# Gated recurrence, multi-head attention, two-direction Mamba and mixture-of-experts layer stack

A Trainium2 kernel in raw Bass, and a series of changes to it. Each change is traced through the code, then its result is given.

The kernel runs a recurrent mixing stage and then the stages in `STAGES` on 2048 tokens of width 128; every engine has its own instruction stream, and within a stage cross-engine order comes from counted semaphores. In `attention_stage`, SP loads three-part BF16 copies of queries and keys into the double-buffered `S.qs` and `S.ks`, one group of four heads per buffer half. The tensor engine first forms products for the row maxima in a ring of three PSUM banks, signalled by `ring_full`; the vector engine reduces them and returns the banks through `ring_free`. The negated maxima are split on GpSimd, transposed through the ring and written by `place_max` into rows 72 to 74 of `S.qs`, so that `score` yields shifted products. ScalarE takes the exponential, `weigh` accumulates values and denominators in `o_bank`, and `norm_out` divides and stores into `S.v`.

## The inputs

The reference program's inputs, by name, type and shape:

~~~text
L0_attn_x: float32 [1, 2048, 128]
L0_attn_phazor_init_re: float32 [128]
L0_attn_phazor_init_im: float32 [128]
L0_attn_phazor_angle: float32 [128]
L0_attn_ln_minus_ln_phazor_abs: float32 [128]
L0_attn_last_conv_re: float32 [128]
L0_attn_last_conv_im: float32 [128]
L0_attn_ln_phazor_scale: float32 [128]
L0_ffn_W_r: float32 [128, 128]
L0_ffn_W_k: float32 [128, 128]
L0_ffn_W_v: float32 [128, 128]
L0_ffn_mu_r: float32 [128]
L0_ffn_mu_k: float32 [128]
L1_attn_norm_g: float32 [128]
L1_attn_norm_b: float32 [128]
L1_attn_f_Win: float32 [512, 128]
L1_attn_f_convw: float32 [256, 1, 4]
L1_attn_f_convb: float32 [256]
L1_attn_f_Wx: float32 [40, 256]
L1_attn_f_Wdt: float32 [256, 8]
L1_attn_f_bdt: float32 [256]
L1_attn_f_Alog: float32 [256, 16]
L1_attn_f_D: float32 [256]
L1_attn_f_Wout: float32 [128, 256]
L1_attn_b_Win: float32 [512, 128]
L1_attn_b_convw: float32 [256, 1, 4]
L1_attn_b_convb: float32 [256]
L1_attn_b_Wx: float32 [40, 256]
L1_attn_b_Wdt: float32 [256, 8]
L1_attn_b_bdt: float32 [256]
L1_attn_b_Alog: float32 [256, 16]
L1_attn_b_D: float32 [256]
L1_attn_b_Wout: float32 [128, 256]
L1_ffn_ln1_g: float32 [128]
L1_ffn_ln1_b: float32 [128]
L1_ffn_ln2_g: float32 [128]
L1_ffn_ln2_b: float32 [128]
L1_ffn_wq: float32 [128, 128]
L1_ffn_bq: float32 [128]
L1_ffn_wk: float32 [128, 128]
L1_ffn_bk: float32 [128]
L1_ffn_wv: float32 [128, 128]
L1_ffn_bv: float32 [128]
L1_ffn_wo: float32 [128, 128]
L1_ffn_bo: float32 [128]
L1_ffn_gate_w: float32 [128, 8]
L1_ffn_gate_b: float32 [8]
L1_ffn_w1: float32 [8, 128, 512]
L1_ffn_b1: float32 [8, 512]
L1_ffn_w2: float32 [8, 512, 128]
L1_ffn_b2: float32 [8, 128]
~~~

## The kernel

This version passes the check below. Parts that the changes do not touch are left out, as marked.

~~~python
from contextlib import ExitStack
import numpy as np
import concourse.bass as bass
from concourse import mybir
F32 = mybir.dt.float32
BF16 = mybir.dt.bfloat16
I32 = mybir.dt.int32
ALU = mybir.AluOpType
ACT = mybir.ActivationFunctionType
AX = mybir.AxisListType
P = 128
T = 2048
NT = T // P
CH = 512
NCH = T // CH
TPC = CH // P
EPS = 1e-5
TWO_PI = 2 * np.pi
SIN_SCALE = 6.283185
ROUND = 12582912.0
NH, HD = 16, 8
NE, NF = 8, 512
NFB = NF // P
DI, NS, KC, DR = 256, 16, 4, 8
NB = DI // P
VECS = ["init_re", "init_im", "angle", "lnml", "lc_re", "lc_im", "ln_scale", "mu_r", "mu_k",
# ... lines 27 to 31 left out
VCOL = {n: i for i, n in enumerate(VECS)}
NV = len(VECS)
class Shared:
    def enter_sem(self, nc, name):
        handle = nc.alloc_semaphore(name=name)
# ... lines 37 to 42 left out
def natural(dram):
    return dram.rearrange("o (i p) d -> p (o i) d", p=P)
def layer0_stage(nc, S, dr):
    with ExitStack() as ctx:
        def sb(name, shape, dt=F32):
            return ctx.enter_context(nc.sbuf_tensor(name, shape, dt))
        def sem(name):
            return S.enter_sem(nc, name)
        X = sb("l0_x", [P, NT, P])
        XN = sb("l0_xn", [P, NT, P])
# ... lines 53 to 74 left out
        W = sb("l0_w", [P, 3, P])
# ... lines 76 to 98 left out
        def _(sp):
            sp.dma_start(S.vec[:, :], dr["vecs"]).then_inc(vec_in, 16)
            for q in range(4):
                sp.dma_start(X[:, 4 * q:4 * q + 4, :], natural(dr["x"])[:, 4 * q:4 * q + 4, :]).then_inc(x_in[q], 16)
            sp.dma_start(W[:, :, :], dr["w_mix"].rearrange("m c d -> c m d")).then_inc(w_in, 16)
            sp.wait_ge(w_in, 16)
# ... lines 105 to 157 left out
        def _(dve):
# ... lines 159 to 186 left out
            link(dve.tensor_scalar(p_im[:, :], p_re[:, :], ROUND, -ROUND, ALU.add, ALU.add))
            dve.sem_inc(turn_ready, 1)
            link(dve.tensor_tensor(whole[:, :], p_re[:, :], p_im[:, :], ALU.subtract))
            dve.sem_inc(turn_ready, 1)
            dve.wait_ge(rabs_ready, 1)
            link(dve.tensor_scalar(gate, r_abs, -1.0, 1.0, ALU.mult, ALU.add))
# ... lines 193 to 217 left out
            dve.scalar_tensor_tensor(out=xk[:, :], in0=dx[:, :], scalar=V("mu_k"), in1=x_prev,
                                     op0=ALU.mult, op1=ALU.add).then_inc(mixin_ready, 1)
            dve.tensor_tensor_scan(turns[:, :], r_abs.to_broadcast([P, T]), p_re[:, :], in_re, ALU.mult, ALU.add)
            link(dve.tensor_tensor_scan(whole[:, :], r_abs.to_broadcast([P, T]), p_im[:, :], in_im,
                                        ALU.mult, ALU.add))
            dve.tensor_tensor(p_re[:, :], turns[:, :], cosT[:, :], ALU.mult)
            link(dve.tensor_tensor(p_im[:, :], whole[:, :], sinT[:, :], ALU.mult))
            link(dve.tensor_tensor(s_mix[:, :], p_re[:, :], p_im[:, :], ALU.subtract))
            for c in range(NCH):
                sl = slice(c * CH, (c + 1) * CH)
                dve.wait_ge(val_done, c + 1)
                dve.wait_ge(act_done, 2 * c + 1)
# ... lines 230 to 249 left out
            link(dve.tensor_scalar(w2v[:, :], w2v[:, :], EPS, None, ALU.add))
            dve.sem_inc(w2_ready, 1)
            link(dve.tensor_tensor(S.res[:, :, :], X[:, :, :], S.xn1[:, :, :], ALU.add))
            dve.wait_ge(rstd2_ready, 1)
# ... lines 254 to 256 left out
        def _(pe):
# ... lines 258 to 266 left out
            def value(c):
# ... lines 268 to 270 left out
                pe.matmul(banks[4 + c % 2][:, :], W[:, 2, :], kact[:, c * CH:(c + 1) * CH],
                          start=True, stop=True).then_inc(val_done, 1)
            for c in range(NCH):
                if c >= 2:
                    pe.wait_ge(act_done, 2 * (c - 1))
                pe.matmul(banks[2 * (c % 2)][:, :], W[:, 0, :], xr[:, c * CH:(c + 1) * CH],
                          start=True, stop=True).then_inc(proj_done, 1)
                pe.matmul(banks[2 * (c % 2) + 1][:, :], W[:, 1, :], xk[:, c * CH:(c + 1) * CH],
                          start=True, stop=True).then_inc(proj_done, 1)
                if c >= 1:
                    value(c - 1)
# ... lines 282 to 290 left out
            for c in range(NCH):
# ... lines 292 to 295 left out
                for i in range(TPC):
                    k = TPC - 1 - i
                    mm = pe.matmul(banks[4 + c][:, P * k:P * (k + 1)], XN[:, TPC * c + i, :], S.flip[:, :],
                                   start=True, stop=True)
                mm.then_inc(xh_psum, 1)
NG = 4
HG = NH // NG
DQ = 9 * HD
DM = DQ + 3
VW = 32
def attention_prep_stage(nc, S, dr):
    with ExitStack() as ctx:
        def sb(name, shape, dt=F32):
            return ctx.enter_context(nc.sbuf_tensor(name, shape, dt))
        def sem(name):
            return S.enter_sem(nc, name)
        W = sb("ap_w", [P, 3, P])
# ... lines 313 to 327 left out
        def _(sp):
            for i, n in enumerate(("wq", "wk", "wv")):
                sp.dma_start(W[:, i, :], dr[n]).then_inc(w_in, 16)
            sp.dma_start(bv[:, :], dr["bv"]).then_inc(w_in, 16)
            sp.wait_ge(ones_ready, 1)
            for buf in range(2):
                sp.dma_start(S.ks[DQ:DM, buf, :].rearrange("r (h t) -> r h t", t=T),
                             S.ones[0:3, :].unsqueeze(1).to_broadcast([3, HG, T])).then_inc(ones_in, 16)
            for w in range(2):
                sp.wait_ge(parts_ready, w + 1)
                sp.dma_start(S.qk_dram[w].rearrange("i f t -> f i t"), parts[:, :, :]).then_inc(stored[w], 16)
                sp.wait_ge(stored[w], 16)
            sp.wait_ge(ones_in, 16 * 2)
        @block.gpsimd
        def _(pool):
            pool.memset(S.ones[:, :], 1.0).then_inc(ones_ready, 1)
        @block.scalar
        def _(act):
            for w, bias in enumerate(("bq", "bk")):
                if w:
                    act.wait_ge(parts_ready, w)
                    act.wait_ge(stored[0], 16)
                for c in range(NCH):
                    act.wait_ge(qk_psum, NCH * w + c + 1)
                    act.activation(rem[:, c * CH:(c + 1) * CH], banks[4 * w + c][:, :], ACT.Identity,
                                   bias=V(bias)).then_inc(f_ready, 1)
                act.wait_ge(f_ready, NCH * (w + 1))
                act.activation(parts[:, 0, :], rem[:, :], ACT.Copy).then_inc(hi_ready, 1)
        @block.vector
        def _(dve):
# ... lines 358 to 370 left out
            for c in range(NCH):
                dve.wait_ge(v_psum, c + 1)
                for i in range(TPC):
                    dve.tensor_tensor(S.v[:, :, TPC * c + i, :],
                                      banks[c][:, P * i:P * (i + 1)].rearrange("p (g d) -> p g d", g=NG),
                                      bv[:, :].rearrange("p (g d) -> p g d", g=NG), ALU.add).then_inc(v_ready, 1)
        @block.tensor
        def _(pe):
            pe.wait_ge(w_in, 64)
            pe.wait_ge(hn_ready, 1)
            for w in range(2):
                for c in range(NCH):
                    pe.matmul(banks[4 * w + c][:, :], W[:, w, :], hn[:, c * CH:(c + 1) * CH],
                              start=True, stop=True).then_inc(qk_psum, 1)
            pe.wait_ge(f_ready, NCH)
            for c in range(NCH):
                for i in range(TPC):
                    t = TPC * c + i
                    mm = pe.matmul(banks[c][:, P * i:P * (i + 1)], hn[:, P * t:P * (t + 1)], W[:, 2, :],
                                   start=True, stop=True)
                mm.then_inc(v_psum, 1)
def attention_stage(nc, S, dr):
    with ExitStack() as ctx:
        def sb(name, shape, dt=F32):
            return ctx.enter_context(nc.sbuf_tensor(name, shape, dt))
        def sem(name):
            return S.enter_sem(nc, name)
        NSTEP = NG * NCH
        NU = NSTEP * NT
        JOBS = 2 * TPC * NCH
        LEAD = 10
        ROWS = HG * TPC
        vg = sb("at_vg", [P, 2, NT, HG, VW])
        probs = sb("at_probs", [P, 2, 2, 2 * CH])
        osb = sb("at_osb", [P, CH])
        mpart = sb("at_mpart", [P, 2, HG, TPC, NCH])
        mneg = sb("at_mneg", [P, HG, TPC])
        mrem = sb("at_mrem", [P, HG, TPC])
        m3 = sb("at_m3", [P, HG, 3, TPC], BF16)
        mrow = sb("at_mrow", [3 * ROWS, P], BF16)
        rden = sb("at_rden", [P, TPC, HG])
        s_banks = [[S.banks[0], S.banks[1]], [S.banks[2], S.banks[3]]]
        s_pair = S.sc01, S.sc23
        o_bank, ring = S.banks[4], S.banks[5:8]
        loaded = [[sem(f"at_loaded{g}{jp}") for jp in range(HG // 2)] for g in range(NG)]
        mrow_in = sem("at_mrow_in")
        ring_full, ring_free = sem("at_ring_full"), sem("at_ring_free")
        neg_ready, split, m3_ready = sem("at_neg"), sem("at_split"), sem("at_m3")
        scores, probs_ready, weighed = sem("at_scores"), sem("at_probs_ready"), sem("at_weighed")
        vg_clear, vg_ready = sem("at_vg_clear"), sem("at_vg_ready")
        o_copied, rden_ready = sem("at_o_copied"), sem("at_rden_ready")
        block = ctx.enter_context(nc.Block())
        LOADS = 3 * 2 * 2
        MT_AT, OT_AT = 13, 3
        def head(g, j):
            return slice(j * T, (j + 1) * T)
        class Ring:
            def __init__(self):
                self.used = 0
            def take(self):
                self.used += 1
                return self.used - 1
        def pair_job(n):
            s, m = divmod(n, JOBS)
            jp, rest = divmod(m, TPC * NCH)
            i, kc = divmod(rest, NCH)
            return s, jp, i, kc
        def jobs_beside(u, half):
            n = JOBS + LEAD + 2 * u + half
            return [n] if n < NSTEP * JOBS else []
        rows_at, turned_at, uses = {0: 2 * JOBS + 1}, {}, 2 * (JOBS + LEAD) + 1
        for u in range(NU):
            s, kt = divmod(u, NT)
            uses += 2 * len(jobs_beside(u, 0))
            if s and kt == OT_AT:
                uses += 1
                turned_at[s - 1] = uses
            if s + 1 < NSTEP and kt == MT_AT:
                uses += 1
                rows_at[s + 1] = uses
            uses += 2 * len(jobs_beside(u, 1))
        @block.sync
        def _(sp):
            def load(g, j):
                h, buf = HG * g + j, g % 2
                for i in range(3):
                    rows = slice(3 * HD * i, 3 * HD * (i + 1))
                    sp.dma_start(S.qs[rows, buf, head(g, j)],
                                 S.qk_dram[0][i:i + 1, HD * h:HD * (h + 1), :].to_broadcast([3, HD, T]))\
                        .then_inc(loaded[g][j // 2], 16)
                    sp.dma_start(S.ks[rows, buf, head(g, j)],
                                 S.qk_dram[1][:, HD * h:HD * (h + 1), :]).then_inc(loaded[g][j // 2], 16)
            def place_max(s):
                sp.wait_ge(ring_free, rows_at[s])
                g, c = divmod(s, NCH)
                for j in range(HG):
                    sp.dma_start(S.qs[DQ:DM, g % 2, j * T + c * CH:j * T + (c + 1) * CH]
                                 .rearrange("r (i p) -> r i p", p=P),
                                 mrow[3 * TPC * j:3 * TPC * (j + 1), :]).then_inc(mrow_in, 16)
            for j in range(HG):
                load(0, j)
            place_max(0)
            for j in range(HG):
                load(1, j)
            for s in range(1, NSTEP):
                place_max(s)
                g, c = divmod(s, NCH)
                if 1 <= g < NG - 1 and c < 2:
                    sp.wait_ge(scores, 2 * NT * NCH * g)
                    load(g + 1, 2 * c)
                    load(g + 1, 2 * c + 1)
            sp.wait_ge(mrow_in, 16 * HG * NSTEP)
        @block.gpsimd
        def _(pool):
            pool.memset(vg[:, :, :, :, :], 0.0).then_inc(vg_clear, 1)
            pool.wait_ge(vg_clear, 1)
            pool.memset(vg[:, :, :, :, HD:HD + 1], 1.0).then_inc(vg_clear, 1)
            pool.wait_ge(vg_clear, 2)
            def values(g):
                if g >= 2:
                    pool.wait_ge(weighed, NCH * NT * (g - 1))
                pool.tensor_copy(vg[:, g % 2, :, :, 0:HD],
                                 S.v[:, g, :, :].rearrange("p i (j d) -> p i j d", d=HD)).then_inc(vg_ready, 1)
            def split_max(s):
                pool.wait_ge(neg_ready, s + 1)
                if s:
                    pool.wait_ge(ring_free, rows_at[s - 1])
                pool.tensor_copy(m3[:, :, 0, :], mneg[:, :, :]).then_inc(split, 1)
                pool.wait_ge(split, 3 * s + 1)
                pool.tensor_tensor(mrem[:, :, :], mneg[:, :, :], m3[:, :, 0, :], ALU.subtract).then_inc(split, 1)
                pool.wait_ge(split, 3 * s + 2)
                pool.tensor_copy(m3[:, :, 1, :], mrem[:, :, :]).then_inc(split, 1)
                pool.wait_ge(split, 3 * s + 3)
                pool.tensor_tensor(m3[:, :, 2, :], mrem[:, :, :], m3[:, :, 1, :], ALU.subtract).then_inc(m3_ready, 1)
            values(0)
            values(1)
            for s in range(NSTEP):
                split_max(s)
                g, c = divmod(s, NCH)
                if c == 1 and 1 <= g < NG - 1:
                    values(g + 1)
        @block.scalar
        def _(act):
            for u in range(NU):
                s, kt = divmod(u, NT)
                if u >= 2:
                    act.wait_ge(weighed, u - 1)
                for p in range(2):
                    act.wait_ge(scores, 2 * u + p + 1)
                    act.activation(probs[:, u % 2, p, :], s_pair[p], ACT.Exp, scale=float(HD) ** -0.5).then_inc(probs_ready, 1)
                if s and kt == 0:
                    act.wait_ge(weighed, u)
                    if s >= 2:
                        act.wait_ge(ring_full, turned_at[s - 2])
                    act.activation(osb[:, :], o_bank, ACT.Copy).then_inc(o_copied, 1)
            act.wait_ge(weighed, NU)
            act.wait_ge(ring_full, turned_at[NSTEP - 2])
            act.activation(osb[:, :], o_bank, ACT.Copy).then_inc(o_copied, 1)
        @block.vector
        def _(dve):
            r = Ring()
            def maxima(n):
                s, jp, i, kc = pair_job(n)
                for b in range(2):
                    x = r.take()
                    dve.wait_ge(ring_full, x + 1)
                    if s >= 2 and i == 0 and kc == 0:
                        dve.wait_ge(neg_ready, s - 1)
                    dve.reduce_max(mpart[:, s % 2, 2 * jp + b, i, kc:kc + 1], ring[x % 3], AX.X).then_inc(ring_free, 1)
                if n % JOBS == JOBS - 1:
                    dve.wait_ge(ring_free, r.used)
                    if s:
                        dve.wait_ge(m3_ready, s)
                    dve.tensor_reduce(mneg[:, :, :].rearrange("p j i -> p (j i)"),
                                      mpart[:, s % 2, :, :, :].rearrange("p j i c -> p (j i) c"),
                                      AX.X, ALU.max, negate=True).then_inc(neg_ready, 1)
            def place_rows(s):
                x = r.take()
                dve.wait_ge(ring_full, x + 1)
                if s:
                    dve.wait_ge(mrow_in, 16 * HG * s)
                dve.tensor_copy(mrow[:, :], ring[x % 3].bitcast(BF16)[0:3 * ROWS, 0:P]).then_inc(ring_free, 1)
            def norm_out(s):
                x = r.take()
                g, c = divmod(s, NCH)
                dve.wait_ge(ring_full, x + 1)
                turned = ring[x % 3].rearrange("p (i j c) -> p i j c", i=TPC, c=VW)
                if s:
                    dve.wait_ge(ring_free, turned_at[s - 1])
                dve.reciprocal(rden[:, :, :], turned[:, :, :, HD]).then_inc(rden_ready, 1)
                dve.wait_ge(rden_ready, s + 1)
                dve.tensor_tensor(S.v[:, g, TPC * c:TPC * (c + 1), :].rearrange("p i (j d) -> p i j d", d=HD),
                                  turned[:, :, :, 0:HD], rden[:, :, :].unsqueeze(3).to_broadcast([P, TPC, HG, HD]),
                                  ALU.mult).then_inc(ring_free, 1)
            for n in range(JOBS):
                maxima(n)
            place_rows(0)
            for n in range(JOBS, JOBS + LEAD):
                maxima(n)
            for u in range(NU):
                s, kt = divmod(u, NT)
                for n in jobs_beside(u, 0):
                    maxima(n)
                if s and kt == OT_AT:
                    norm_out(s - 1)
                if s + 1 < NSTEP and kt == MT_AT:
                    place_rows(s + 1)
                for n in jobs_beside(u, 1):
                    maxima(n)
            norm_out(NSTEP - 1)
        @block.tensor
        def _(pe):
            r = Ring()
            def maxima(n):
                s, jp, i, kc = pair_job(n)
                g, c = divmod(s, NCH)
                buf = g % 2
                x, y = r.take(), r.take()
                if c == 0 and i == 0 and kc == 0:
                    pe.wait_ge(loaded[g][jp], 16 * LOADS)
                if x >= 3:
                    pe.wait_ge(ring_free, x - 2)
                q = slice(2 * jp * T + c * CH + i * P, 2 * jp * T + c * CH + (i + 1) * P)
                k = slice(2 * jp * T + kc * CH, 2 * jp * T + (kc + 1) * CH)
                pe.matmul(ring[x % 3], S.qs[0:DQ, buf, q], S.ks[0:DQ, buf, k], start=True, stop=True)\
                    .then_inc(ring_full, 1)
                q = slice((2 * jp + 1) * T + c * CH + i * P, (2 * jp + 1) * T + c * CH + (i + 1) * P)
                k = slice((2 * jp + 1) * T + kc * CH, (2 * jp + 1) * T + (kc + 1) * CH)
                if y >= 3:
                    pe.wait_ge(ring_free, y - 2)
                pe.matmul(ring[y % 3], S.qs[0:DQ, buf, q], S.ks[0:DQ, buf, k], start=True, stop=True)\
                    .then_inc(ring_full, 1)
            def turn_max(s):
                x = r.take()
                pe.wait_ge(m3_ready, s + 1)
                pe.wait_ge(ring_free, x - 2)
                pe.transpose(ring[x % 3].bitcast(BF16)[0:3 * ROWS, 0:P], m3[:, :, :, :].rearrange("p j r i -> p (j r i)"),
                             S.identb[:, :]).then_inc(ring_full, 1)
            def turn_out(s):
                x = r.take()
                pe.wait_ge(o_copied, s + 1)
                pe.wait_ge(ring_free, x - 2)
                for i in range(TPC):
                    mm = pe.transpose(ring[x % 3][:, P * i:P * (i + 1)], osb[:, P * i:P * (i + 1)], S.ident[:, :])
                mm.then_inc(ring_full, 1)
            def score(u, p):
                s, kt = divmod(u, NT)
                g, c = divmod(s, NCH)
                if u:
                    pe.wait_ge(probs_ready, 2 * u + p - 1)
                for b in range(2):
                    j = 2 * p + b
                    mm = pe.matmul(s_banks[p][b], S.ks[0:DM, g % 2, j * T + kt * P:j * T + (kt + 1) * P],
                                   S.qs[0:DM, g % 2, j * T + c * CH:j * T + (c + 1) * CH], start=True, stop=True)
                mm.then_inc(scores, 1)
            def weigh(u):
                s, kt = divmod(u, NT)
                g = s // NCH
                if kt == 0:
                    if s:
                        pe.wait_ge(o_copied, s)
                    pe.wait_ge(vg_ready, g + 1)
                pe.wait_ge(probs_ready, 2 * u + 2)
                for j in range(HG):
                    mm = pe.matmul(o_bank[VW * j:VW * (j + 1), :], vg[:, g % 2, kt, j, :],
                                   probs[:, u % 2, j // 2, CH * (j % 2):CH * (j % 2 + 1)],
                                   start=(kt == 0), stop=(kt == NT - 1), tile_position=(0, VW * j))
                mm.then_inc(weighed, 1)
            for n in range(JOBS):
                maxima(n)
            turn_max(0)
            for n in range(JOBS, JOBS + LEAD):
                maxima(n)
            for u in range(NU):
                s, kt = divmod(u, NT)
                if kt == 0:
                    pe.wait_ge(mrow_in, 16 * HG * (s + 1))
                score(u, 0)
                score(u, 1)
                for n in jobs_beside(u, 0):
                    maxima(n)
                if u:
                    weigh(u - 1)
                if s and kt == OT_AT:
                    turn_out(s - 1)
                if s + 1 < NSTEP and kt == MT_AT:
                    turn_max(s + 1)
                for n in jobs_beside(u, 1):
                    maxima(n)
            weigh(NU - 1)
            turn_out(NSTEP - 1)
def attention_out_stage(nc, S, dr):
    with ExitStack() as ctx:
        def sb(name, shape, dt=F32):
            return ctx.enter_context(nc.sbuf_tensor(name, shape, dt))
        def sem(name):
            return S.enter_sem(nc, name)
        W = sb("ao_w", [P, P])
# ... lines 669 to 677 left out
        def _(sp):
            sp.dma_start(W[:, :], dr["wo"]).then_inc(w_in, 16)
            sp.dma_start(bo[:, :], dr["bo"]).then_inc(w_in, 16)
            sp.wait_ge(w_in, 32)
        @block.scalar
        def _(act):
            for c in range(NCH):
                act.wait_ge(oT_psum, c + 1)
                act.activation(oT[:, c * CH:(c + 1) * CH], banks[c][:, :], ACT.Copy).then_inc(oT_ready, 1)
        @block.tensor
        def _(pe):
            for c in range(NCH):
                pe.wait_ge(nat_ready, c + 1)
                for i in range(TPC):
                    mm = pe.transpose(banks[c][:, P * i:P * (i + 1)], nat[:, TPC * c + i, :], S.ident[:, :])
                mm.then_inc(oT_psum, 1)
            pe.wait_ge(w_in, 32)
            for c in range(NCH):
                pe.wait_ge(oT_ready, c + 1)
                for i in range(TPC):
                    t = TPC * c + i
                    mm = pe.matmul(banks[4 + c][:, P * i:P * (i + 1)], oT[:, P * t:P * (t + 1)], W[:, :],
                                   start=True, stop=True)
                mm.then_inc(proj_done, 1)
        @block.vector
        def _(dve):
            for c in range(NCH):
                tiles = slice(TPC * c, TPC * (c + 1))
                dve.tensor_copy(nat[:, tiles, :].rearrange("p i (g d) -> p g i d", g=NG),
                                S.v[:, :, tiles, :]).then_inc(nat_ready, 1)
            dve.wait_ge(w_in, 32)
            for c in range(NCH):
                x2 = S.xn1[:, TPC * c:TPC * (c + 1), :]
                r = S.res[:, TPC * c:TPC * (c + 1), :]
                dve.wait_ge(proj_done, c + 1)
                dve.tensor_tensor(x2, x2, banks[4 + c][:, :].rearrange("p (i d) -> p i d", d=P), ALU.add).then_inc(dve_c, 1)
                dve.wait_ge(dve_c, 3 * c + 1)
                dve.tensor_tensor(x2, x2, bo[:, :].unsqueeze(1).to_broadcast([P, TPC, P]), ALU.add).then_inc(dve_c, 1)
                dve.wait_ge(dve_c, 3 * c + 2)
                dve.tensor_tensor(r, r, x2, ALU.add).then_inc(dve_c, 1)
def attention(nc, S, dr):
    with ExitStack() as ctx:
        S.qk_dram = [nc.dram_tensor(f"{n}_parts", [3, P, T], BF16).ap() for n in "qk"]
        S.v = ctx.enter_context(nc.sbuf_tensor("at_v", [P, NG, NT, HG * HD], F32))[:, :, :, :]
        S.identb = ctx.enter_context(nc.sbuf_tensor("identb", [P, P], BF16))
        with ExitStack() as big:
            S.qs = big.enter_context(nc.sbuf_tensor("at_qs", [P, 2, HG * T], BF16))
            S.ks = big.enter_context(nc.sbuf_tensor("at_ks", [P, 2, HG * T], BF16))
            with ExitStack() as c2:
                S.ones = c2.enter_context(nc.sbuf_tensor("at_ones", [3, T], BF16))
                attention_prep_stage(nc, S, dr)
                S.end_stage(nc)
            attention_stage(nc, S, dr)
            S.end_stage(nc)
        attention_out_stage(nc, S, dr)
        S.end_stage(nc)
BC = 2 * NS
BC3 = 3 * BC
def mamba_prep_stage(nc, S, dr, d):
    name = "fb"[d]
    with ExitStack() as ctx:
        def sb(n, shape, dt=F32):
            return ctx.enter_context(nc.sbuf_tensor(f"mp{name}_{n}", shape, dt))
        def sem(n):
            return S.enter_sem(nc, f"mp{name}_{n}")
# ... lines 743 to 755 left out
        conv_ready, u_ready = sem("conv"), sem("u_ready")
        xd_psum, hi_ready, dtr_ready, split_done = sem("xd_psum"), sem("hi"), sem("dtr_r"), sem("split")
        dt_psum, relu_ready, soft_ready, aexp_ready = sem("dt_psum"), sem("relu"), sem("soft"), sem("aexp")
        exp_ready = sem("exp_ready")
# ... lines 760 to 763 left out
        def _(sp):
            sp.dma_start(w_in_sb[:, :], dr["w_in"][d]).then_inc(w_load, 16)
            sp.dma_start(w_x[:, :, :], dr["w_x"][d].rearrange("(b p) e -> p b e", p=P)).then_inc(w_load, 16)
            sp.dma_start(w_dt[BC3:BC3 + DR, :], dr["w_dt"][d]).then_inc(w_load, 16)
            sp.wait_ge(w_load, 48)
        @block.gpsimd
        def _(pool):
            pool.memset(up[:, :, 0:KC - 1], 0.0).then_inc(pad_ready, 1)
            if d == 0:
                pool.memset(S.sel[:, :], 0.0).then_inc(pool_c, 1)
                sel = S.sel[:, :].rearrange("k (j m) -> k j m", m=P)
                for r in range(3):
                    pool.wait_ge(pool_c, r + 1)
                    pool.affine_select(out=sel, in_=sel, compare_op=ALU.not_equal, fill=1.0, base=-BC * r,
                                       pattern=[[-1, BC], [0, P]], channel_multiplier=1).then_inc(pool_c, 1)
# ... lines 779 to 808 left out
        def _(dve):
# ... lines 810 to 818 left out
            for b in range(NB):
# ... lines 820 to 823 left out
                for k in range(1, KC):
                    ins = dve.scalar_tensor_tensor(out=acc, in0=up[:, b, k:k + T], scalar=V(f"{name}_convw{b}{k}"),
                                                   in1=acc, op0=ALU.mult, op1=ALU.add)
                    if k < KC - 1:
                        link(ins)
                    else:
                        ins.then_inc(conv_ready, 1)
            dve.wait_ge(hi_ready, 1)
# ... lines 832 to 848 left out
        def _(pe):
            pe.wait_ge(w_load, 48)
            pe.wait_ge(xm_ready, 1)
            for which, done, free in ((0, u_psum, None), (1, z_psum, u_out)):
                for b in range(NB):
                    if free is not None:
                        pe.wait_ge(free, b + 1)
                    for c in range(NCH):
                        col = DI * which + P * b
                        mm = pe.matmul(banks[4 * b + c], w_in_sb[:, col:col + P], xm[:, c * CH:(c + 1) * CH],
                                       start=True, stop=True)
                    mm.then_inc(done, 1)
            pe.wait_ge(z_out, 1)
# ... lines 862 to 869 left out
            for b in range(NB):
                if b:
                    pe.wait_ge(split_done, 1)
                for c in range(NCH):
                    mm = pe.matmul(banks[(4, 0)[b] + c], w_dt[BC3:BC3 + DR, P * b:P * (b + 1)],
                                   dtr[BC3:BC3 + DR, c * CH:(c + 1) * CH], start=True, stop=True)
                mm.then_inc(dt_psum, 1)
def mamba_scan_stage(nc, S, dr, d):
    name = "fb"[d]
    with ExitStack() as ctx:
        def sb(n, shape, dt=F32):
            return ctx.enter_context(nc.sbuf_tensor(f"ms{name}_{n}", shape, dt))
        def sem(n):
            return S.enter_sem(nc, f"ms{name}_{n}")
# ... lines 884 to 890 left out
        NK = NCH * NS
        block = ctx.enter_context(nc.Block())
        def cols(k):
            return slice((k // NS) * CH, (k // NS + 1) * CH)
        @block.scalar
        def _(act):
            for k in range(NK):
                n = k % NS
                for b in range(NB):
                    if k >= 1:
                        act.wait_ge(scanned, NB * (k - 1) + b + 1)
                    act.activation(decay[b], S.dt[:, b, cols(k)], ACT.Exp,
                                   scale=S.aneg[:, NS * b + n:NS * b + n + 1]).then_inc(decay_ready, 1)
                act.wait_ge(c_spread, k + 1)
                if k >= 2:
                    act.wait_ge(weighted, NB * (k - 1))
                act.activation(crow[:, k % 2, :], c_bank[k % 2], ACT.Copy).then_inc(c_copied, 1)
        @block.vector
        def _(dve):
# ... lines 910 to 914 left out
            for k in range(NK):
# ... lines 916 to 919 left out
                dve.tensor_tensor(inject[:, k % 2, :, :], S.dtu[:, :, cols(k)],
                                  b_bank[k % 2].unsqueeze(1).to_broadcast([P, NB, CH]), ALU.mult).then_inc(injected, 1)
                for b in range(NB):
                    dve.wait_ge(decay_ready, NB * k + b + 1)
# ... lines 924 to 927 left out
                    dve.tensor_tensor_scan(S.h[:, b, n, :], decay[b], inject[:, k % 2, b, :],
                                           S.h[:, b, n, CH - 1:CH] if c else 0.0, ALU.mult, ALU.add).then_inc(scanned, 1)
                if c and n == 0:
                    gate(c - 1)
            gate(NCH - 1)
        @block.gpsimd
        def _(pool):
            for k in range(NK):
                pool.wait_ge(c_copied, k + 1)
                if k >= 2:
                    pool.wait_ge(summed, k - 1)
                for b in range(NB):
                    pool.wait_ge(scanned, NB * k + b + 1)
                    pool.tensor_tensor(hc[:, k % 2, b, :], S.h[:, b, k % NS, :], crow[:, k % 2, :],
                                       ALU.mult).then_inc(weighted, 1)
        @block.tensor
        def _(pe):
            def spread(k):
                n = k % NS
                if k >= 2:
                    pe.wait_ge(injected, k - 1)
                pe.matmul(b_bank[k % 2], S.sel[:, P * n:P * (n + 1)], S.bc[:, cols(k)],
                          start=True, stop=True).then_inc(b_spread, 1)
                if k >= 2:
                    pe.wait_ge(c_copied, k - 1)
                pe.matmul(c_bank[k % 2], S.sel[:, P * (NS + n):P * (NS + n + 1)], S.bc[:, cols(k)],
                          start=True, stop=True).then_inc(c_spread, 1)
            spread(0)
            spread(1)
            for k in range(NK):
                c, n = divmod(k, NS)
                if k + 2 < NK:
                    spread(k + 2)
                for b in range(NB):
                    if n == 0:
                        if c:
                            pe.wait_ge(y_free, NB * (c - 1) + b + 1)
                        pe.matmul(y_bank[b], S.diag[:, b, :], S.u[:, b, cols(k)], start=True, stop=False)
                for b in range(NB):
                    pe.wait_ge(weighted, NB * k + b + 1)
                    mm = pe.matmul(y_bank[b], S.ident[:, :], hc[:, k % 2, b, :], start=False, stop=(n == NS - 1))
                mm.then_inc(summed, 1)
def mamba_out_stage(nc, S, dr, d):
    name = "fb"[d]
    with ExitStack() as ctx:
        def sem(n):
            return S.enter_sem(nc, f"mo{name}_{n}")
        w_out = ctx.enter_context(nc.sbuf_tensor(f"mo{name}_w", [P, NB, P], F32))
        nat = ctx.enter_context(nc.sbuf_tensor(f"mo{name}_nat", [P, NCH, CH], F32))
# ... lines 977 to 980 left out
        def _(sp):
            sp.dma_start(w_out[:, :, :], dr["w_out"][d].rearrange("(b p) e -> p b e", p=P)).then_inc(w_load, 16)
            sp.wait_ge(w_load, 16)
        @block.tensor
        def _(pe):
            pe.wait_ge(w_load, 16)
            for c in range(NCH):
                for i in range(TPC):
                    t = TPC * c + i
                    for b in range(NB):
                        mm = pe.matmul(banks[c][:, P * i:P * (i + 1)], S.zs[:, b, P * t:P * (t + 1)], w_out[:, b, :],
                                       start=(b == 0), stop=(b == NB - 1))
                mm.then_inc(out_psum, 1)
            if d:
                for c in range(NCH):
                    pe.wait_ge(nat_ready, c + 1)
                    pe.matmul(banks[4 + c], S.flip[:, :], nat[:, c, :], start=True, stop=True).then_inc(turned, 1)
        @block.scalar
        def _(act):
            if d:
                for c in range(NCH):
                    act.wait_ge(out_psum, c + 1)
                    act.activation(nat[:, c, :], banks[c], ACT.Copy).then_inc(nat_ready, 1)
        @block.vector
        def _(dve):
            for c in range(NCH):
                if d == 0:
                    dve.wait_ge(out_psum, c + 1)
                    r = S.res[:, TPC * c:TPC * (c + 1), :]
                    dve.tensor_tensor(r, r, banks[c].rearrange("p (i d) -> p i d", d=P), ALU.add).then_inc(added, 1)
                else:
                    dve.wait_ge(turned, c + 1)
                    for i in range(TPC):
                        r = S.res[:, NT - 1 - (TPC * c + i), :]
                        dve.tensor_tensor(r, r, banks[4 + c][:, P * i:P * (i + 1)], ALU.add).then_inc(added, 1)
def mamba(nc, S, dr):
    with ExitStack() as ctx:
        def sb(n, shape, dt=F32):
            return ctx.enter_context(nc.sbuf_tensor(f"m_{n}", shape, dt))
# ... lines 1020 to 1024 left out
        for d in range(2):
            mamba_prep_stage(nc, S, dr, d)
            S.end_stage(nc)
            with ExitStack() as c2:
                S.h = c2.enter_context(nc.sbuf_tensor(f"m_h{d}", [P, NB, NS, CH], F32))
# ... lines 1030 to 1033 left out
def moe_prep_stage(nc, S, dr):
    with ExitStack() as ctx:
        def sb(n, shape, dt=F32):
            return ctx.enter_context(nc.sbuf_tensor(f"xp_{n}", shape, dt))
        def sem(n):
            return S.enter_sem(nc, f"xp_{n}")
# ... lines 1040 to 1054 left out
        def _(sp):
            sp.dma_start(gw[:, :], dr["gate_w"]).then_inc(w_load, 16)
            sp.dma_start(gb[:, :], dr["gate_b"]).then_inc(w_load, 16)
            sp.dma_start(b2[:, :], dr["b2"]).then_inc(w_load, 16)
            sp.wait_ge(w_load, 48)
        @block.gpsimd
        def _(pool):
            pool.iota(rank_i[:, :], pattern=[[-1, NE]], base=NE, channel_multiplier=0).then_inc(rank_ready, 1)
        @block.scalar
        def _(act):
            act.wait_ge(var_ready, 1)
            act.activation(lnv[:, :], lnv[:, :], ACT.Ln).then_inc(act_c, 1)
            act.wait_ge(act_c, 1)
            act.activation(rstd[:, :], lnv[:, :], ACT.Exp, scale=-0.5).then_inc(rstd_ready, 1)
            for c in range(NCH):
                act.wait_ge(xn_psum, c + 1)
                act.activation(S.hn2[:, c * CH:(c + 1) * CH], banks[c], ACT.Identity, bias=V("ln2_b"),
                               scale=V("ln2_g")).then_inc(hn_ready, 1)
            for c in range(NCH):
                act.wait_ge(ohT_psum, c + 1)
                act.activation(ohT[:, c * CH:(c + 1) * CH], banks[c][0:NE, :], ACT.Copy).then_inc(ohT_ready, 1)
        @block.vector
        def _(dve):
# ... lines 1078 to 1097 left out
            link(dve.tensor_tensor(lg[:, :, :], banks[4][:, 0:NT * NE].rearrange("p (i e) -> p i e", e=NE),
                                   gb[:, :].unsqueeze(1).to_broadcast([P, NT, NE]), ALU.add))
            link(dve.tensor_reduce(top[:, :], lg[:, :, :], AX.X, ALU.max))
            link(dve.tensor_tensor(pick[:, :, :], lg[:, :, :], top[:, :].unsqueeze(2).to_broadcast([P, NT, NE]),
                                   ALU.is_ge))
            link(dve.tensor_tensor(pick[:, :, :], pick[:, :, :], rank[:, :].unsqueeze(1).to_broadcast([P, NT, NE]),
# ... lines 1104 to 1136 left out
def moe_stage(nc, S, dr):
    with ExitStack() as ctx:
        def sb(n, shape, dt=F32):
            return ctx.enter_context(nc.sbuf_tensor(f"xe_{n}", shape, dt))
        def sem(n):
            return S.enter_sem(nc, f"xe_{n}")
# ... lines 1143 to 1148 left out
        NP = NE // 2
        @block.sync
        def _(sp):
            def load(e, par):
                sp.dma_start(w1[:, par, :], dr["w1"][bass.ds(e, 1)].rearrange("o h f -> h (o f)")).then_inc(w_load[par], 16)
                sp.dma_start(w2[:, par, :, :], dr["w2"][bass.ds(e, 1)].rearrange("o (b p) h -> p (o b) h", p=P))\
                    .then_inc(w_load[par], 16)
                sp.dma_start(b1[:, par, :], dr["b1"][bass.ds(e, 1)].rearrange("o p b -> p (o b)")).then_inc(w_load[par], 16)
            load(0, 0)
            load(1, 1)
            with sp.Fori(0, NP - 1) as ep:
                for par in range(2):
                    sp.wait_ge(y_psum, ep * (2 * NCH) + (NCH * (par + 1) + 2))
                    load(ep * 2 + (2 + par), par)
        @block.scalar
        def _(act):
            with act.Fori(0, NP) as ep:
                for par in range(2):
                    for c in range(NCH):
                        step = NCH * par + c
                        act.wait_ge(y_psum, ep * (2 * NCH) + (step + 1))
                        for f in range(NFB):
                            act.wait_ge(mid_psum, ep * (2 * NCH * NFB) + (NFB * step + f + 1))
                            act.activation(mid[:, c % 2, f, :], banks[f], ACT.Relu,
                                           bias=b1[:, par, f:f + 1]).then_inc(mid_ready, 1)
# ... lines 1174 to 1190 left out
        def _(pe):
            pe.sem_inc(mid_ready, NFB)
            pe.sem_inc(y_psum, 2)
            def hidden(ep, par, c):
                step = NCH * par + c
                for f in range(NFB):
                    pe.wait_ge(mid_ready, ep * (2 * NCH * NFB) + (NFB * step + f + 1))
                    pe.matmul(banks[f], w1[:, par, P * f:P * (f + 1)], S.hn2[:, c * CH:(c + 1) * CH],
                              start=True, stop=True).then_inc(mid_psum, 1)
            def output(ep, par, c):
                step = NCH * par + c
# ... lines 1202 to 1217 left out
def moe(nc, S, dr):
    with ExitStack() as ctx:
        S.hn2 = ctx.enter_context(nc.sbuf_tensor("x_hn2", [P, T], F32))
        S.oh = ctx.enter_context(nc.sbuf_tensor("x_oh", [P, NT, NE], F32))
# ... lines 1222 to 1225 left out
def build(nc, dr, out, upto=9):
    with ExitStack() as ctx:
        S = Shared()
        S.sems = []
        S.ident = ctx.enter_context(nc.sbuf_tensor("ident", [P, P], F32))
        S.flip = ctx.enter_context(nc.sbuf_tensor("flip", [P, P], F32))
        S.vec = ctx.enter_context(nc.sbuf_tensor("vec", [P, NV], F32))
        S.res = ctx.enter_context(nc.sbuf_tensor("res", [P, NT, P], F32))
        S.xn1 = ctx.enter_context(nc.sbuf_tensor("xn1", [P, NT, P], F32))
        S.xh = ctx.enter_context(nc.sbuf_tensor("xh", [P, 2, T], F32))
        psum = ctx.enter_context(nc.psum_tensor("psum", [P, 8 * CH], F32))
# ... lines 1237 to 1243 left out
        with nc.semaphore("out_done") as out_done, nc.Block() as block:
            @block.sync
            def _(sp):
                sp.dma_start(natural(out), S.res[:, :, :]).then_inc(out_done, 16)
                sp.wait_ge(out_done, 16)
STAGES = [attention, mamba, moe]
# ... lines 1250 to 1286 left out
def kernel(**inputs):
# ... lines 1288 to 1291 left out
    dr = {k: nc.dram_tensor(f"in_{k}", v.shape, mybir.dt.from_np(v.dtype), kind="ExternalInput").ap()
          for k, v in arrays.items()}
    out = nc.dram_tensor("out_0", (1, T, P), F32, kind="ExternalOutput").ap()
# ... lines 1295 to 1298 left out
~~~

## The check

Each version is built for the chip and then run in the instruction-level simulator with its race detector on. The run must end, and the outputs must be finite and agree with the reference within bounds. A version can fail by a data race (a PSUM bank conflict among them), a semaphore race, a deadlock, NaN or inf, wrong values, a read of memory that it has not written, or a refusal by the build. The simulator fills memory that was never written with NaN and refuses most reads of bytes that still belong to an earlier tile.

## Change 1, to the kernel above

~~~diff
--- before.py
+++ after.py
@@ -400,6 +400,7 @@
         JOBS = 2 * TPC * NCH
         LEAD = 10
         ROWS = HG * TPC
+        HALF = 8 * HD
         vg = sb("at_vg", [P, 2, NT, HG, VW])
         probs = sb("at_probs", [P, 2, 2, 2 * CH])
         osb = sb("at_osb", [P, CH])
@@ -412,7 +413,7 @@
         s_banks = [[S.banks[0], S.banks[1]], [S.banks[2], S.banks[3]]]
         s_pair = S.sc01, S.sc23
         o_bank, ring = S.banks[4], S.banks[5:8]
-        loaded = [[sem(f"at_loaded{g}{jp}") for jp in range(HG // 2)] for g in range(NG)]
+        loaded = [sem(f"at_loaded{g}") for g in range(NG)]
         mrow_in = sem("at_mrow_in")
         ring_full, ring_free = sem("at_ring_full"), sem("at_ring_free")
         neg_ready, split, m3_ready = sem("at_neg"), sem("at_split"), sem("at_m3")
@@ -420,7 +421,7 @@
         vg_clear, vg_ready = sem("at_vg_clear"), sem("at_vg_ready")
         o_copied, rden_ready = sem("at_o_copied"), sem("at_rden_ready")
         block = ctx.enter_context(nc.Block())
-        LOADS = 3 * 2 * 2
+        LOADS = 3 * (2 * HG + HG)
         MT_AT, OT_AT = 13, 3
         def head(g, j):
             return slice(j * T, (j + 1) * T)
@@ -457,9 +458,18 @@
                     rows = slice(3 * HD * i, 3 * HD * (i + 1))
                     sp.dma_start(S.qs[rows, buf, head(g, j)],
                                  S.qk_dram[0][i:i + 1, HD * h:HD * (h + 1), :].to_broadcast([3, HD, T]))\
-                        .then_inc(loaded[g][j // 2], 16)
+                        .then_inc(loaded[g], 16)
                     sp.dma_start(S.ks[rows, buf, head(g, j)],
-                                 S.qk_dram[1][:, HD * h:HD * (h + 1), :]).then_inc(loaded[g][j // 2], 16)
+                                 S.qk_dram[1][:, HD * h:HD * (h + 1), :]).then_inc(loaded[g], 16)
+                if j % 2:
+                    for i in range(3):
+                        n = 3 if i < 2 else 2
+                        rows = slice(64 + 3 * HD * i, 64 + 3 * HD * i + n * HD)
+                        sp.dma_start(S.qm[rows, buf, head(g, j // 2)],
+                                     S.qk_dram[0][i:i + 1, HD * h:HD * (h + 1), :].to_broadcast([n, HD, T]))\
+                            .then_inc(loaded[g], 16)
+                        sp.dma_start(S.km[rows, buf, head(g, j // 2)],
+                                     S.qk_dram[1][0:n, HD * h:HD * (h + 1), :]).then_inc(loaded[g], 16)
             def place_max(s):
                 sp.wait_ge(ring_free, rows_at[s])
                 g, c = divmod(s, NCH)
@@ -586,19 +596,15 @@
                 g, c = divmod(s, NCH)
                 buf = g % 2
                 x, y = r.take(), r.take()
-                if c == 0 and i == 0 and kc == 0:
-                    pe.wait_ge(loaded[g][jp], 16 * LOADS)
-                if x >= 3:
-                    pe.wait_ge(ring_free, x - 2)
+                if y >= 3:
+                    pe.wait_ge(ring_free, y - 2)
                 q = slice(2 * jp * T + c * CH + i * P, 2 * jp * T + c * CH + (i + 1) * P)
                 k = slice(2 * jp * T + kc * CH, 2 * jp * T + (kc + 1) * CH)
-                pe.matmul(ring[x % 3], S.qs[0:DQ, buf, q], S.ks[0:DQ, buf, k], start=True, stop=True)\
+                pe.matmul(ring[x % 3], S.qs[0:HALF, buf, q], S.ks[0:HALF, buf, k], start=True, stop=True)\
                     .then_inc(ring_full, 1)
-                q = slice((2 * jp + 1) * T + c * CH + i * P, (2 * jp + 1) * T + c * CH + (i + 1) * P)
-                k = slice((2 * jp + 1) * T + kc * CH, (2 * jp + 1) * T + (kc + 1) * CH)
-                if y >= 3:
-                    pe.wait_ge(ring_free, y - 2)
-                pe.matmul(ring[y % 3], S.qs[0:DQ, buf, q], S.ks[0:DQ, buf, k], start=True, stop=True)\
+                q = slice(jp * T + c * CH + i * P, jp * T + c * CH + (i + 1) * P)
+                k = slice(jp * T + kc * CH, jp * T + (kc + 1) * CH)
+                pe.matmul(ring[y % 3], S.qm[64:64 + HALF, buf, q], S.km[64:64 + HALF, buf, k], start=True, stop=True)\
                     .then_inc(ring_full, 1)
             def turn_max(s):
                 x = r.take()
@@ -636,6 +642,7 @@
                                    probs[:, u % 2, j // 2, CH * (j % 2):CH * (j % 2 + 1)],
                                    start=(kt == 0), stop=(kt == NT - 1), tile_position=(0, VW * j))
                 mm.then_inc(weighed, 1)
+            pe.wait_ge(loaded[0], 16 * LOADS)
             for n in range(JOBS):
                 maxima(n)
             turn_max(0)
@@ -723,6 +730,8 @@
         with ExitStack() as big:
             S.qs = big.enter_context(nc.sbuf_tensor("at_qs", [P, 2, HG * T], BF16))
             S.ks = big.enter_context(nc.sbuf_tensor("at_ks", [P, 2, HG * T], BF16))
+            S.qm = big.enter_context(nc.sbuf_tensor("at_qm", [P, 2, HG // 2 * T], BF16))
+            S.km = big.enter_context(nc.sbuf_tensor("at_km", [P, 2, HG // 2 * T], BF16))
             with ExitStack() as c2:
                 S.ones = c2.enter_context(nc.sbuf_tensor("at_ones", [3, T], BF16))
                 attention_prep_stage(nc, S, dr)
~~~

The change moves half of the maxima products onto new buffers `S.qm` and `S.km`, contracts 64 rows, and replaces the per-pair load semaphores by one `loaded[g]` per group. Two things are to be checked: whether every group's first `maxima` on the tensor engine is ordered after that group's loads, and whether `load(g + 1, ...)` overwrites `S.qm` and `S.km` only after their last readers.

`load(g, j)` issues six transfers per head into `S.qs` and `S.ks`, and six more into `S.qm` and `S.km` for odd `j`: 4 × 6 + 2 × 6 = 36 per group, so each `loaded[g]` climbs to 576. The tensor engine's only wait on them is `pe.wait_ge(loaded[0], 16 * LOADS)`. Group 1 starts at job 128, in trip u = 43, behind waits on `ring_free` and `mrow_in`; no engine waits on `loaded[1]`. SP ends on `sp.wait_ge(mrow_in, 16 * HG * NSTEP)`, which counts `place_max` transfers only. The Trainium skill, "DMA: Bandwidth & Descriptors", says that completion is not FIFO per issuing engine, and that count is not a wait for the increments of `loaded[1]`.

Overwriting waits for `scores` at 128g. Group g − 1's last `maxima` is in trip 64g − 22, ahead of `score(64g - 1, 1)`, and matmuls complete in program order, so this place holds.

The missing wait leaves group 1's 36 increments unordered. A reset of `loaded[1]` after the stage can be followed by a late increment: a semaphore race.

Verdict: it fails with a semaphore race.

Result: the version failed with a semaphore race.

~~~text
SemaphoreRace: Pool (I-9213) clears semaphore 101:at_loaded1 from 576 to 0 but is not ordered after these increments of it, which may then land after it:
  SP (I-704) (incremented it to 16)
  SP (I-705) (incremented it to 32)
  SP (I-706) (incremented it to 48)
  SP (I-707) (incremented it to 64)
  SP (I-708) (incremented it to 80)
  SP (I-709) (incremented it to 96)
  SP (I-710) (incremented it to 112)
  SP (I-711) (incremented it to 128)
~~~

## Change 2, to the kernel above

~~~diff
--- before.py
+++ after.py
@@ -400,6 +400,7 @@
         JOBS = 2 * TPC * NCH
         LEAD = 10
         ROWS = HG * TPC
+        HALF = 8 * HD
         vg = sb("at_vg", [P, 2, NT, HG, VW])
         probs = sb("at_probs", [P, 2, 2, 2 * CH])
         osb = sb("at_osb", [P, CH])
@@ -412,7 +413,7 @@
         s_banks = [[S.banks[0], S.banks[1]], [S.banks[2], S.banks[3]]]
         s_pair = S.sc01, S.sc23
         o_bank, ring = S.banks[4], S.banks[5:8]
-        loaded = [[sem(f"at_loaded{g}{jp}") for jp in range(HG // 2)] for g in range(NG)]
+        loaded = [sem(f"at_loaded{g}") for g in range(NG)]
         mrow_in = sem("at_mrow_in")
         ring_full, ring_free = sem("at_ring_full"), sem("at_ring_free")
         neg_ready, split, m3_ready = sem("at_neg"), sem("at_split"), sem("at_m3")
@@ -420,7 +421,7 @@
         vg_clear, vg_ready = sem("at_vg_clear"), sem("at_vg_ready")
         o_copied, rden_ready = sem("at_o_copied"), sem("at_rden_ready")
         block = ctx.enter_context(nc.Block())
-        LOADS = 3 * 2 * 2
+        LOADS = 3 * (2 * HG + HG)
         MT_AT, OT_AT = 13, 3
         def head(g, j):
             return slice(j * T, (j + 1) * T)
@@ -457,9 +458,18 @@
                     rows = slice(3 * HD * i, 3 * HD * (i + 1))
                     sp.dma_start(S.qs[rows, buf, head(g, j)],
                                  S.qk_dram[0][i:i + 1, HD * h:HD * (h + 1), :].to_broadcast([3, HD, T]))\
-                        .then_inc(loaded[g][j // 2], 16)
+                        .then_inc(loaded[g], 16)
                     sp.dma_start(S.ks[rows, buf, head(g, j)],
-                                 S.qk_dram[1][:, HD * h:HD * (h + 1), :]).then_inc(loaded[g][j // 2], 16)
+                                 S.qk_dram[1][:, HD * h:HD * (h + 1), :]).then_inc(loaded[g], 16)
+                if j % 2:
+                    for i in range(3):
+                        n = 3 if i < 2 else 2
+                        rows = slice(64 + 3 * HD * i, 64 + 3 * HD * i + n * HD)
+                        sp.dma_start(S.qm[rows, buf, head(g, j // 2)],
+                                     S.qk_dram[0][i:i + 1, HD * h:HD * (h + 1), :].to_broadcast([n, HD, T]))\
+                            .then_inc(loaded[g], 16)
+                        sp.dma_start(S.km[rows, buf, head(g, j // 2)],
+                                     S.qk_dram[1][0:n, HD * h:HD * (h + 1), :]).then_inc(loaded[g], 16)
             def place_max(s):
                 sp.wait_ge(ring_free, rows_at[s])
                 g, c = divmod(s, NCH)
@@ -586,19 +596,15 @@
                 g, c = divmod(s, NCH)
                 buf = g % 2
                 x, y = r.take(), r.take()
-                if c == 0 and i == 0 and kc == 0:
-                    pe.wait_ge(loaded[g][jp], 16 * LOADS)
-                if x >= 3:
-                    pe.wait_ge(ring_free, x - 2)
+                if y >= 3:
+                    pe.wait_ge(ring_free, y - 2)
                 q = slice(2 * jp * T + c * CH + i * P, 2 * jp * T + c * CH + (i + 1) * P)
                 k = slice(2 * jp * T + kc * CH, 2 * jp * T + (kc + 1) * CH)
-                pe.matmul(ring[x % 3], S.qs[0:DQ, buf, q], S.ks[0:DQ, buf, k], start=True, stop=True)\
+                pe.matmul(ring[x % 3], S.qs[0:HALF, buf, q], S.ks[0:HALF, buf, k], start=True, stop=True)\
                     .then_inc(ring_full, 1)
-                q = slice((2 * jp + 1) * T + c * CH + i * P, (2 * jp + 1) * T + c * CH + (i + 1) * P)
-                k = slice((2 * jp + 1) * T + kc * CH, (2 * jp + 1) * T + (kc + 1) * CH)
-                if y >= 3:
-                    pe.wait_ge(ring_free, y - 2)
-                pe.matmul(ring[y % 3], S.qs[0:DQ, buf, q], S.ks[0:DQ, buf, k], start=True, stop=True)\
+                q = slice(jp * T + c * CH + i * P, jp * T + c * CH + (i + 1) * P)
+                k = slice(jp * T + kc * CH, jp * T + (kc + 1) * CH)
+                pe.matmul(ring[y % 3], S.qm[64:64 + HALF, buf, q], S.km[64:64 + HALF, buf, k], start=True, stop=True)\
                     .then_inc(ring_full, 1)
             def turn_max(s):
                 x = r.take()
@@ -636,6 +642,7 @@
                                    probs[:, u % 2, j // 2, CH * (j % 2):CH * (j % 2 + 1)],
                                    start=(kt == 0), stop=(kt == NT - 1), tile_position=(0, VW * j))
                 mm.then_inc(weighed, 1)
+            pe.wait_ge(loaded[0], 16 * LOADS)
             for n in range(JOBS):
                 maxima(n)
             turn_max(0)
@@ -645,6 +652,8 @@
                 s, kt = divmod(u, NT)
                 if kt == 0:
                     pe.wait_ge(mrow_in, 16 * HG * (s + 1))
+                if kt == 4 and s % NCH == NCH - 2 and s // NCH + 1 < NG:
+                    pe.wait_ge(loaded[s // NCH + 1], 16 * LOADS)
                 score(u, 0)
                 score(u, 1)
                 for n in jobs_beside(u, 0):
@@ -723,6 +732,8 @@
         with ExitStack() as big:
             S.qs = big.enter_context(nc.sbuf_tensor("at_qs", [P, 2, HG * T], BF16))
             S.ks = big.enter_context(nc.sbuf_tensor("at_ks", [P, 2, HG * T], BF16))
+            S.qm = big.enter_context(nc.sbuf_tensor("at_qm", [P, 2, HG // 2 * T], BF16))
+            S.km = big.enter_context(nc.sbuf_tensor("at_km", [P, 2, HG // 2 * T], BF16))
             with ExitStack() as c2:
                 S.ones = c2.enter_context(nc.sbuf_tensor("at_ones", [3, T], BF16))
                 attention_prep_stage(nc, S, dr)
~~~

The change gives half of the maxima products their own buffers `S.qm` and `S.km`, contracts 64 rows, and waits once per group on a merged `loaded[g]`. Two things are to be checked: whether the wait at `kt == 4` precedes the next group's first `maxima` without blocking its own loads, and whether the single `ring_free` wait of `y - 2` covers both ring banks.

The new wait stands in front of `score(u, 0)` at step 4g + 2, `kt == 4`, which is trip 64g + 36. Job n runs in trip (n − 42) // 2, so group g + 1's first job, 128(g + 1), comes in trip 64g + 43. The count 16 × 36 equals what `load` issues: 24 transfers into `S.qs` and `S.ks`, 12 into `S.qm` and `S.km`. SP issues `load(1, j)` after `place_max(0)`, whose 65 ring releases precede trip 0. The loads of groups 2 and 3 need `scores` at 128g, given by trip 64g − 1, and `place_max(4g + 1)`, fed by `turn_max` in trip 64g + 13. Every prerequisite is ahead of the wait, so it orders the reads and blocks nothing it needs.

Ring use x takes the bank of use x − 3 and needs `ring_free` at x − 2. With y = x + 1, `y - 2` is one more, so both banks are covered. Use y − 3 was issued before this pair, so its release never waits on the pair. Rows 64 to 127 of `S.qm` and `S.km` are fully written: 24 + 24 + 16. The eight rows dropped from each product are third part times third part; the maximum is only a shift, which the values and the denominator in `o_bank` share, so the quotient does not depend on them.

Verdict: it passes the check.

Result: the version passed the check.

## Change 3, on top of change 2

~~~diff
--- before.py
+++ after.py
@@ -416,10 +416,10 @@
         loaded = [sem(f"at_loaded{g}") for g in range(NG)]
         mrow_in = sem("at_mrow_in")
         ring_full, ring_free = sem("at_ring_full"), sem("at_ring_free")
-        neg_ready, split, m3_ready = sem("at_neg"), sem("at_split"), sem("at_m3")
+        neg_ready, split, m3_ready, mrow_ready = sem("at_neg"), sem("at_split"), sem("at_m3"), sem("at_mrow_ready")
         scores, probs_ready, weighed = sem("at_scores"), sem("at_probs_ready"), sem("at_weighed")
         vg_clear, vg_ready = sem("at_vg_clear"), sem("at_vg_ready")
-        o_copied, rden_ready = sem("at_o_copied"), sem("at_rden_ready")
+        o_copied, rden_ready, o_normed = sem("at_o_copied"), sem("at_rden_ready"), sem("at_o_normed")
         block = ctx.enter_context(nc.Block())
         LOADS = 3 * (2 * HG + HG)
         MT_AT, OT_AT = 13, 3
@@ -439,16 +439,14 @@
         def jobs_beside(u, half):
             n = JOBS + LEAD + 2 * u + half
             return [n] if n < NSTEP * JOBS else []
-        rows_at, turned_at, uses = {0: 2 * JOBS + 1}, {}, 2 * (JOBS + LEAD) + 1
+        turned_at, uses = {}, 2 * (JOBS + LEAD) + 1
         for u in range(NU):
             s, kt = divmod(u, NT)
             uses += 2 * len(jobs_beside(u, 0))
             if s and kt == OT_AT:
                 uses += 1
                 turned_at[s - 1] = uses
-            if s + 1 < NSTEP and kt == MT_AT:
-                uses += 1
-                rows_at[s + 1] = uses
+            uses += s + 1 < NSTEP and kt == MT_AT
             uses += 2 * len(jobs_beside(u, 1))
         @block.sync
         def _(sp):
@@ -471,7 +469,7 @@
                         sp.dma_start(S.km[rows, buf, head(g, j // 2)],
                                      S.qk_dram[1][0:n, HD * h:HD * (h + 1), :]).then_inc(loaded[g], 16)
             def place_max(s):
-                sp.wait_ge(ring_free, rows_at[s])
+                sp.wait_ge(mrow_ready, s + 1)
                 g, c = divmod(s, NCH)
                 for j in range(HG):
                     sp.dma_start(S.qs[DQ:DM, g % 2, j * T + c * CH:j * T + (c + 1) * CH]
@@ -504,7 +502,7 @@
             def split_max(s):
                 pool.wait_ge(neg_ready, s + 1)
                 if s:
-                    pool.wait_ge(ring_free, rows_at[s - 1])
+                    pool.wait_ge(mrow_ready, s)
                 pool.tensor_copy(m3[:, :, 0, :], mneg[:, :, :]).then_inc(split, 1)
                 pool.wait_ge(split, 3 * s + 1)
                 pool.tensor_tensor(mrem[:, :, :], mneg[:, :, :], m3[:, :, 0, :], ALU.subtract).then_inc(split, 1)
@@ -559,19 +557,22 @@
                 dve.wait_ge(ring_full, x + 1)
                 if s:
                     dve.wait_ge(mrow_in, 16 * HG * s)
-                dve.tensor_copy(mrow[:, :], ring[x % 3].bitcast(BF16)[0:3 * ROWS, 0:P]).then_inc(ring_free, 1)
+                dve.tensor_copy(mrow[:, :], ring[x % 3].bitcast(BF16)[0:3 * ROWS, 0:P]).then_inc(mrow_ready, 1)
+                dve.sem_inc(ring_free, 1)
             def norm_out(s):
                 x = r.take()
                 g, c = divmod(s, NCH)
                 dve.wait_ge(ring_full, x + 1)
                 turned = ring[x % 3].rearrange("p (i j c) -> p i j c", i=TPC, c=VW)
                 if s:
-                    dve.wait_ge(ring_free, turned_at[s - 1])
+                    dve.wait_ge(o_normed, s)
                 dve.reciprocal(rden[:, :, :], turned[:, :, :, HD]).then_inc(rden_ready, 1)
                 dve.wait_ge(rden_ready, s + 1)
                 dve.tensor_tensor(S.v[:, g, TPC * c:TPC * (c + 1), :].rearrange("p i (j d) -> p i j d", d=HD),
                                   turned[:, :, :, 0:HD], rden[:, :, :].unsqueeze(3).to_broadcast([P, TPC, HG, HD]),
-                                  ALU.mult).then_inc(ring_free, 1)
+                                  ALU.mult).then_inc(o_normed, 1)
+                dve.wait_ge(o_normed, s + 1)
+                dve.sem_inc(ring_free, 1)
             for n in range(JOBS):
                 maxima(n)
             place_rows(0)
~~~

The change signals the row copy and the normalised output on `mrow_ready` and `o_normed`, and raises `ring_free` by separate `dve.sem_inc` calls. Two things are to be checked: whether `ring_free` in `place_rows` rises only after the copy has finished reading its ring bank, and whether `norm_out` finishes reading its bank and `rden` before either is reused.

In `place_rows` the copy now carries `.then_inc(mrow_ready, 1)`, and `dve.sem_inc(ring_free, 1)` follows it with no wait between. The Trainium skill, "PSUM — Partial Sum Buffer", says that a sequencer instruction waits only for earlier ones to be dispatched, so this increment can land while the copy, and reductions ahead of it, still run.

Ring uses: 64 + 1 + 20 = 85 before trip 0, then four per trip, so trip 13 starts at use 137. Its first job takes 137 and 138, `place_rows(1)` takes 139, and its second job takes 140 and 141, waiting for `ring_free` at 139. That should mean that the `reduce_max` of use 138 has finished. It can equally be reached by use 137's release plus the early `sem_inc` of use 139. Use 141 then writes bank 141 % 3 = 0, which use 138 may still be reading.

`norm_out` is sound: `dve.wait_ge(o_normed, s + 1)` puts its `sem_inc` behind the multiply, and the next `reciprocal` waits for the same count before rewriting `rden`. The wait at 139 has two possible sources, which is a semaphore race.

Verdict: it fails with a semaphore race.

Result: the version failed with a semaphore race.

~~~text
SemaphoreRace: PE (I-5066) waits for semaphore $106 at_ring_free >= 139, which can be met by DVE (I-2659) (incremented it to 138), DVE (I-2661) (incremented it to 139) and also by DVE (I-2659) (incremented it to 138), DVE (I-2665) (incremented it to 140): on hardware the wait may pass after either.
~~~

## Change 4, to the kernel above

~~~diff
--- before.py
+++ after.py
@@ -420,7 +420,7 @@
         vg_clear, vg_ready = sem("at_vg_clear"), sem("at_vg_ready")
         o_copied, rden_ready = sem("at_o_copied"), sem("at_rden_ready")
         block = ctx.enter_context(nc.Block())
-        LOADS = 3 * 2 * 2
+        LOADS = 3 * (2 * HG + HG)
         MT_AT, OT_AT = 13, 3
         def head(g, j):
             return slice(j * T, (j + 1) * T)
~~~

The change sets `LOADS`, the number of transfers the tensor engine waits for on each `loaded[g][jp]`, to 36. Two things are to be checked: whether the transfers issued by `load` raise each `loaded[g][jp]` to `16 * LOADS`, and whether `place_max(0)`, which precedes the loads of group 1, can get its `ring_free` count from the `maxima` behind that wait.

Here `loaded[g][j // 2]` is one semaphore per pair of heads. `load(g, j)` issues three transfers into `S.qs` and three into `S.ks`, each adding 16, and two heads share the pair's semaphore: 12 transfers, 192. Each group's heads are loaded once. The first `maxima` on the tensor engine waits for `loaded[0][0]` at 16 × 36 = 576, which 192 never reaches.

SP, after `load(0, j)` for four heads, enters `place_max(0)` and waits for `ring_free` at `rows_at[0]` = 2 × 32 + 1 = 65. Those releases come from the vector engine, whose first `maxima` waits for `ring_full` at 1, which the tensor engine's first product would raise. That product is behind the wait for 576, so `ring_free` stays 0 and SP never reaches `load(1, j)`; those loads would raise `loaded[1]` only, not `loaded[0][0]`.

The other engines hang from the same point. ScalarE waits for `scores` at 1, and GpSimd, after `values(0)` and `values(1)`, waits in `split_max(0)` for `neg_ready` at 1. All five engines are parked and none can raise another's count: a deadlock.

Verdict: it deadlocks.

Result: the version deadlocked.

~~~text
DeadlockException: Deadlock detected!
simulate(): machine quiescent with 60 timeline(s) still parked — deadlock:
  core 0 I-1002: parked on SemWait { wait: SyncWait { sync_type: semaphore, id: 114, ant_name: Some("at_scores"), wait_mode: sem_ge_imm, wait_value: Some(1), wait_reg: None }, receive_overhead_ns: 8 }
  core 0 I-1004: parked on DeviceAcquire { device: Engine { engine: Activation, component: WAIT_STAGE }, role: OTHER, parts: DeviceParts { mask: 65535, mode: 0 } }
  core 0 I-1006: parked on DeviceAcquire { device: Engine { engine: Activation, component: WAIT_STAGE }, role: OTHER, parts: DeviceParts { mask: 65535, mode: 0 } }
  core 0 I-1008: parked on DeviceAcquire { device: Engine { engine: Activation, component: WAIT_STAGE }, role: OTHER, parts: DeviceParts { mask: 65535, mode: 0 } }
[cut]
~~~
